# A change to a kernel

A Trainium2 kernel in raw Bass. Each change is traced through the code before it is run; then its result is given, and at the end why.

## The inputs

The reference program's inputs, by name, type and shape:

~~~text
x: float32 [16, 128, 256]
ctx_2048: float32 [16, 128, 256]
L0_attn_Wq: float32 [256, 256]
L0_attn_bq: float32 [256]
L0_attn_Wk: float32 [64, 256]
L0_attn_bk: float32 [64]
L0_attn_Wv: float32 [64, 256]
L0_attn_bv: float32 [64]
L0_attn_Wo: float32 [256, 256]
L0_attn_bo: float32 [256]
L0_attn_q_gain: float32 [16]
L0_xattn_time_decay: float32 [256]
L0_xattn_time_first: float32 [256]
L0_ffn_up_weight: float32 [1024, 256]
L0_ffn_down_weight: float32 [256, 1024]
L0_ffn_up_scale: float32 [1024]
L0_ffn_down_scale: float32 [256]
L0_ffn_output_scale: float32 [1]
~~~

## The kernel

This version passes the check below. Parts that the changes do not touch are left out, as marked.

~~~python
from contextlib import ExitStack
import numpy as np
import concourse.bass as bass
from concourse import mybir
ALU = mybir.AluOpType
ACT = mybir.ActivationFunctionType
F32 = mybir.dt.float32
F16 = mybir.dt.float16
BF16 = mybir.dt.bfloat16
I32 = mybir.dt.int32
AX_X = mybir.AxisListType.X
B, S, D = 16, 128, 256
H, KVH = 16, 4
HD = D // H
KVD = KVH * HD
NQK = H + KVH
QK = NQK * HD
DFF = 1024
T = 2
PAIRS = B // T
NC = D // 128
NJ = DFF // 128
E = D + 2 * KVD
REP = H // KVH
VW = 32
QTR = 32
BR = 96
HB = REP + 1
BLOCKS = T * HB + T
SEG = S + 1
MASKED = -1e30
RMS_EPS = 1.1920929e-07
LN_EPS = 1e-5
GAIN_LIMIT = 16.0
U_MAX = 60.0
U_MIN = -50.0
K_UP = 20.0
def build(nc, x, xT, ctxT, wqkv, biases, gains, wo, decay_in, first_in, up, down, up_s, down_s, out_s,
          rope_cos, rope_sin, ident_in, out):
    with ExitStack() as ctx:
        def sb(name, shape, dt=F32):
            return ctx.enter_context(nc.sbuf_tensor(name, shape, dt))
        def sem(name):
            return ctx.enter_context(nc.semaphore(name))
        banks = ctx.enter_context(nc.psum_tensor("banks", [128, 8, 512], F32))
        HID_N = 2
        XT_N = 4
        X_N = 3
        CTX_N = 2
        V_N = 4
        SQ_N = 1
        RSC_N = 2
        ROPE_N = 1
        ROT_N = 2
        QN_N = 2
        STACK_N = 3
        ROWS_N = 3
        PROBS_N = 3
        ATT_N = 1
        R1_N = 2
        X1_N = 2
        MV_N = 2
        KE_N = 2
        Z_N = 2
        X2_N = 3
        R3_N = 2
        OUT_N = 2
# ... lines 68 to 123 left out
        row_max = sb("row_max", [128, T * KVH, REP])
        shift = sb("shift", [128, S])
        probs = sb("probs", [128, PROBS_N, KVH, REP, S])
        prec = sb("prec", [128, T, H])
        att_un = sb("att_un", [128, T, REP, S])
        att = sb("att", [128, ATT_N, T, H, HD])
        attT_sb = sb("attT_sb", [128, NC, T, 128])
        r1 = sb("r1", [128, R1_N, T, D])
        x1 = sb("x1", [128, X1_N, T, D])
        stats = [sb(f"stats{n}", [128, MV_N, T, 3]) for n in range(3)]
        veps = [sb(f"veps{n}", [128, MV_N, T]) for n in range(3)]
        rstd = [sb(f"rstd{n}", [128, MV_N, T]) for n in range(3)]
        offset = [sb(f"offset{n}", [128, MV_N, T]) for n in range(3)]
        ke = sb("ke", [128, KE_N, NC, 2, T, SEG])
        state = sb("state", [128, 2 * NC * T * SEG + 1])
        ratio = sb("ratio", [128, NC, 2, T, S])
        newt = sb("newt", [128, NC, T, S])
        rec0 = sb("rec0", [128, NC, T, S])
        ny = sb("ny", [128, NC, T, S])
        z = sb("z", [128, Z_N, T, D])
        x2 = sb("x2", [128, X2_N, T, D])
        x2hi = sb("x2hi", [128, NC, T, S], F16)
        x2lo = sb("x2lo", [128, NC, T, S], F16)
        hid = sb("hid", [128, HID_N, 2, T * S])
        hid_hi = sb("hid_hi", [128, NJ, T * S], F16)
        hid_lo = sb("hid_lo", [128, NJ, T * S], F16)
        r3 = sb("r3", [128, R3_N, T, D])
        outb = sb("outb", [128, OUT_N, T, D])
        up_f = sb("up_f", [128, NC, DFF])
        dn_f = sb("dn_f", [128, NJ, D])
        tables = probs[:, 0].rearrange("p g j s -> p (g j s)")
        masked_f = tables[:, 0:4 * REP * QTR].rearrange("p (u j q) -> p u j q", u=4, j=REP)
        maskq_f = tables[:, 1024:1024 + REP * S].rearrange("p (j s) -> p j s", j=REP)
        later_f = probs[:, 1]
        spare = probs[0:BR, 2].rearrange("p g j s -> p (g j s)")
        bias_in = spare[:, 0:E + D]
        bias_rest = spare[:, E + D:2 * (E + D)]
        names = dict(
            qkv_mm=1, scores_mm=8, pv_mm=8, un_tr=2, attT_tr=1, wo_mm=1, x1T_tr=1, ny_tr=1, x2T_tr=1, up_mm=4, dn_mm=4,
            rows_mm=8, rows_max=8, max_tr=1, shift_done=1,
            v_out=1, sq_done=1, ssum_done=1, ln_rms=1, y0_done=1, ysq_done=1, vy_done=1, ny0_done=1,
            rscale_done=1, cos_done=1, sin_done=2, rot_done=1, qn_done=1, hi_done=1, lo_done=1, stack_done=2,
            probs_done=4, un_out=2, prec_done=1, att_done=1, attT_out=1,
            r1_done=1, ag1=1, ve1=1, rs1=1, x1_done=2,
            ek_done=2, kv_done=1, scan_done=1, ratio_done=2, ln_done=1, rec0_done=1, newt_done=1, guess_done=1,
            ny_done=1, z_done=1, ag2=1, ve2=1, rs2=1, x2_done=2,
            x2hi_done=1, x2lo_done=1, hid_done=8, hi0_done=1, hi1_done=1, hi2_done=1, hi3_done=1,
            lo0_done=1, lo1_done=1, lo2_done=1, lo3_done=1,
            o3_done=1, r3_done=1, ag3=1, ve3=1, rs3=1, out_done=2, of1=2, of2=2, of3=2, msq_done=1, vy3_done=1)
        ON = dict(
            qn_done="GGVVGGGV",
            hi_done="AGGGGAGA",
            lo_done="VGVVGGGG",
            stack_done="AVAAAAAA",
            kv_done="VGVVGVGG",
            newt_done="GGGVGGVG",
            guess_done="VVVGGVGV",
            lo2_done="GGGVGGVV",
            r3_done="GGVGVVVV")
        PJ = (0, 2, 4, 0, 2, 0, 6, 2)
        SC = (((2, 6), (2, 4)), ((0, 4), (2, 4)), ((6, 4), (0, 4)), ((2, 4), (6, 4)),
              ((0, 4), (0, 4)), ((4, 2), (2, 4)), ((6, 4), (6, 2)), ((2, 0), (4, 6)))
        PV = ((6, 7), (2, 3), (0, 1), (6, 7), (0, 1), (2, 3), (2, 3), (0, 1))
        AC = (6, 2, 0, 7, 0, 0, 5, 6)
        WO = (6, 2, 1, 6, 4, 4, 3, 3)
        X1 = (3, 6, 6, 6, 4, 2, 6, 5)
        YT = (0, 7, 0, 5, 3, 5, 3, 5)
        X2 = (7, 5, 6, 2, 7, 3, 7, 0)
        DN = (1, 4, 5, 6, 0, 1, 4, 6)
        UP = ((7, 6, 1, 0), (6, 5, 4, 7), (6, 2, 3, 4), (2, 4, 3, 3),
              (7, 2, 0, 1), (4, 7, 5, 6), (4, 7, 5, 6), (7, 5, 1, 7))
        IN_SBUF = ((0, 0, 1, 0), (0, 0, 1, 0), (0, 0, 1, 0), (0, 0, 1, 0),
                   (0, 0, 1, 0), (0, 0, 1, 0), (0, 0, 1, 0), (0, 0, 1, 0))
        LAST_IN_PSUM = (0, 0, 0, 0, 0, 0, 0, 1)
        WHOLE = ()
        FIRST = 2
        first_bank = banks[:, FIRST:FIRST + 2].rearrange("p b f -> p (b f)").bitcast(F16)
        sems = {n: sem(n) for n in names if n not in ON}
        sems.update({n + on: sem(n + on) for n in ON for on in sorted(set(ON[n]))})
        slots = dict(xT_in=XT_N, x_in=X_N, ctx_in=CTX_N, rows_in=ROWS_N, stored=OUT_N)
        moved = {n: [sem(f"{n}{k}") for k in range(slots[n])] for n in slots}
        project_in = [sem(f"project_in{c}") for c in range(NC)]
        first_xT_in = [sem(f"first_xT_in{c}") for c in range(NC)]
        idle_ready = sem("idle_ready")
        ident_half = sem("ident_half")
        first_tr = sem("first_tr")
        first_out = sem("first_out")
        bias_in_done = sem("bias_in_done")
        bias_out_in = sem("bias_out_in")
        bias_out_ready = sem("bias_out_ready")
        gains_in = sem("gains_in")
        rope_in = sem("rope_in")
        params_in = sem("params_in")
        wo_in = sem("wo_in")
        up_in = sem("up_in")
        down_in = sem("down_in")
        ident_done = sem("ident_done")
        bias_ones = sem("bias_ones")
        bias_ready = sem("bias_ready")
        eps_ready = sem("eps_ready")
        value_ready = sem("value_ready")
        masks_made = sem("masks_made")
        masks_ready = sem("masks_ready")
        pads_ready = sem("pads_ready")
        guard_ready = sem("guard_ready")
        gain_ready = sem("gain_ready")
        small_ready = sem("small_ready")
        rates_ready = sem("rates_ready")
        now_ready = sem("now_ready")
        decay_ready = sem("decay_ready")
        up_ready = sem("up_ready")
        dn_signs = sem("dn_signs")
        dn_ready = sem("dn_ready")
        def signal(name, p):
            return sems[name + ON[name][p]] if name in ON else sems[name]
        def done(eng, name, p, k=None):
            k = names[name] if k is None else k
            before = ON[name][:p].count(ON[name][p]) if name in ON else p
            eng.wait_ge(signal(name, p), before * names[name] + k)
        def turn(name, p):
            return p - 1 if name in ("rows_in", "xT_in") else p
        def arrival(name, p):
            return moved[name][turn(name, p) % slots[name]]
        def landed(eng, name, p):
            eng.wait_ge(arrival(name, p), 16 * (turn(name, p) // slots[name] + 1))
        def hidden(p, n):
            if n in WHOLE:
                return hid[:, p % HID_N]
            if IN_SBUF[p][n]:
                return hid[:, sum(IN_SBUF[q][n] for q in range(p)) % HID_N]
            return banks[:, UP[p][n]].rearrange("p (j s) -> p j s", j=2)
        def down_of(j):
            return dn_f[:, j] if j // 2 in WHOLE else dn_sb[:, j]
        def scaled(p):
            return banks[:, DN[p]].rearrange("p (t d) -> p t d", t=T) if LAST_IN_PSUM[p] else r3[:, p % R3_N]
        def alone(eng):
            eng.nop(nofuse=True)
# ... lines 261 to 264 left out
        PARAMS = 16 * len(params)
        ROPE_IN = 16 * len(rope_loads)
        GAINS = 7
        WARM = 8
        SMALL = 6
        MASKS = 8
        GUARDS = 3
# ... lines 272 to 274 left out
            def load_xT(p):
                sp.dma_start(xT_sb[:, p % XT_N], xT[p]).then_inc(arrival("xT_in", p), 16)
            def load_x(p):
                sp.dma_start(x_sb[:, p % X_N], x[p]).then_inc(arrival("x_in", p), 16)
            def load_ctx(p):
                sp.dma_start(ctxT_sb[:, p % CTX_N], ctxT[p]).then_inc(arrival("ctx_in", p), 16)
            def head_rows(p):
                done(sp, "stack_done", p)
                sp.dma_start_transpose(rows[:, p % ROWS_N], stack[:, p % STACK_N].rearrange("p b g r d -> p (b g r d)"))\
                    .then_inc(arrival("rows_in", p), 16)
            def store(p):
                done(sp, "out_done", p)
                sp.dma_start(out[p], outb[:, p % OUT_N]).then_inc(arrival("stored", p), 16)
# ... lines 288 to 365 left out
            def first_rows():
                done(pe, "stack_done", 0)
                pe.wait_ge(ident_half, 1)
                for b in range(BLOCKS):
                    mm = nc.tensor.transpose(first_bank[:, b * 128:(b + 1) * 128],
                                             stack[:, 0, b].rearrange("p g r d -> p (g r d)"), id_h[:])
                mm.then_inc(first_tr, 1)
            def rows_there(p):
                if p == 0:
                    pe.wait_ge(first_out, 2)
                else:
                    landed(pe, "rows_in", p)
# ... lines 378 to 422 left out
            def products(p, t):
                done(pe, "probs_done", p, 2 * (t + 1))
                if t == 0:
                    done(pe, "v_out", p)
                    if p == 0:
                        pe.wait_ge(value_ready, 1)
                for g in range(KVH):
                    r = VW * g
                    nc.tensor.matmul(banks[r:r + VW, PV[p][t], :], v_sb[:, p % V_N, t, g, :],
                                     probs[:, (T * p + t) % PROBS_N, g].rearrange("p j s -> p (j s)"),
                                     start=True, stop=True).then_inc(sems["pv_mm"], 1)
            def attention_to_tokens(p, t):
                done(pe, "un_out", p, t + 1)
                if p == 0 and t == 0:
                    pe.wait_ge(ident_done, 16)
                for j in range(REP):
                    mm = nc.tensor.transpose(banks[:, PV[p][t], j * 128:(j + 1) * 128], att_un[:, t, j, :], id_f[:])
                mm.then_inc(sems["un_tr"], 1)
            def attention_to_channels(p):
                done(pe, "att_done", p)
                a = att[:, p % ATT_N].rearrange("p t h d -> p t (h d)")
                for c in range(NC):
                    for t in range(T):
                        mm = nc.tensor.transpose(banks[:, AC[p], (2 * c + t) * 128:(2 * c + t + 1) * 128],
                                                 a[:, t, c * 128:(c + 1) * 128], id_f[:])
                mm.then_inc(sems["attT_tr"], 1)
            def project_out(p):
                done(pe, "attT_out", p)
                if p == 0:
                    pe.wait_ge(wo_in, 16)
                    pe.wait_ge(bias_out_ready, 4)
                nc.tensor.matmul(banks[:, WO[p]], ones_b[:], bias_rows[:, E:E + D].unsqueeze(1).to_broadcast([BR, T, D]),
                                 start=True, stop=False)
                for t in range(T):
                    for c in range(NC):
                        mm = nc.tensor.matmul(banks[:, WO[p], t * D:(t + 1) * D], attT_sb[:, c, t, :], wo_sb[:, c, :],
                                              start=False, stop=(t == T - 1 and c == NC - 1))
                mm.then_inc(sems["wo_mm"], 1)
            def x1_to_channels(p):
                done(pe, "x1_done", p)
                for c in range(NC):
                    for t in range(T):
                        mm = nc.tensor.transpose(banks[:, X1[p], (2 * c + t) * 128:(2 * c + t + 1) * 128],
                                                 x1[:, p % X1_N, t, c * 128:(c + 1) * 128], id_f[:])
                mm.then_inc(sems["x1T_tr"], 1)
            def mixed_to_tokens(p):
                done(pe, "ny_done", p)
                for t in range(T):
                    for c in range(NC):
                        mm = nc.tensor.transpose(banks[:, YT[p], t * D + c * 128:t * D + (c + 1) * 128], ny[:, c, t, :],
                                                 id_f[:])
                mm.then_inc(sems["ny_tr"], 1)
            def x2_to_channels(p):
                done(pe, "x2_done", p)
                for c in range(NC):
                    for t in range(T):
                        mm = nc.tensor.transpose(banks[:, X2[p], (2 * c + t) * 128:(2 * c + t + 1) * 128],
                                                 x2[:, p % X2_N, t, c * 128:(c + 1) * 128], id_f[:])
                mm.then_inc(sems["x2T_tr"], 1)
# ... lines 482 to 782 left out
        def _(act):
# ... lines 784 to 789 left out
            def masks():
                act.wait_ge(masks_made, 2)
                for u in range(4):
                    r = QTR * u
                    nc.scalar.activation(masked[r:r + QTR], masked_f[r:r + QTR, u], ACT.Copy).then_inc(masks_ready, 1)
                    nc.scalar.activation(later[r:r + QTR], later_f[r:r + QTR, u], ACT.Copy).then_inc(masks_ready, 1)
            def decay_rates():
                act.wait_ge(params_in, PARAMS)
                nc.scalar.activation(tdec2[:], tdec[:], ACT.Exp).then_inc(rates_ready, 1)
                act.wait_ge(rates_ready, 1)
                nc.scalar.activation(tdec[:], tdec2[:], ACT.Exp, scale=-1.0).then_inc(rates_ready, 1)
            def now_gains():
                act.wait_ge(small_ready, SMALL)
                nc.scalar.activation(now_gain[:], u_clip[:], ACT.Exp).then_inc(now_ready, 1)
            def up_signs():
                act.wait_ge(up_in, 16)
                nc.scalar.activation(up_sb[:], up_f[:], ACT.Sign).then_inc(up_ready, 1)
            def down_signs():
                act.wait_ge(down_in, 16)
                nc.scalar.activation(dn_f[:], dn_f[:], ACT.Sign).then_inc(dn_signs, 1)
            def down_weights():
                act.wait_ge(dn_signs, 1)
                act.wait_ge(small_ready, SMALL)
                for j in range(NJ):
                    nc.scalar.activation(down_of(j), dn_f[:, j], ACT.Copy, scale=ups_pow[:, j:j + 1]).then_inc(dn_ready, 1)
            def squares(p):
                done(act, "qkv_mm", p)
                nc.scalar.activation(sq[:, p % SQ_N].rearrange("p (t h) d -> p t (h d)", t=T), banks[:, PJ[p]:PJ[p] + T, 0:QK],
                                     ACT.Square, scale=HD ** -0.5).then_inc(sems["sq_done"], 1)
            def take_values(p):
                done(act, "qkv_mm", p)
                nc.scalar.activation(v_sb[:, p % V_N, :, :, 0:HD],
                                     banks[:, PJ[p]:PJ[p] + T, QK:E].rearrange("p t (g d) -> p t g d", g=KVH),
                                     ACT.Copy).then_inc(sems["v_out"], 1)
            def mean_log(p):
                done(act, "ssum_done", p)
                if p == 0:
                    act.wait_ge(eps_ready, 3)
                nc.scalar.activation(lnms[:], ssum[:], ACT.Ln, bias=rms_eps[:, 0:1]).then_inc(sems["ln_rms"], 1)
            def first_root(p):
                done(act, "ln_rms", p)
                nc.scalar.activation(y0[:], lnms[:], ACT.Exp, scale=-0.5).then_inc(sems["y0_done"], 1)
            def high_heads(p):
                done(act, "qn_done", p)
                nc.scalar.activation(stack[:, p % STACK_N, 0:T * HB, :, 0, :].rearrange("p b g d -> p (b g) d"),
                                     qn[:, p % QN_N], ACT.Copy).then_inc(signal("hi_done", p), 1)
            def swap_keys(p):
                done(act, "lo_done", p)
                done(act, "hi_done", p)
                k = stack[:, p % STACK_N, 0:T * HB].rearrange("p (t b) g r d -> p t b g r d", t=T)[:, :, REP]
                for to, of in ((0, 1), (1, 0)):
                    nc.scalar.activation(stack[:, p % STACK_N, T * HB:BLOCKS, :, to, :], k[:, :, :, of, :], ACT.Copy)\
                        .then_inc(signal("stack_done", p), 1)
            def first_rows_out():
                act.wait_ge(first_tr, 1)
                half = 8
                nc.scalar.activation(rows[:, 0, 0:half].rearrange("p b s -> p (b s)"), first_bank[:, 0:half * 128], ACT.Copy)\
                    .then_inc(first_out, 1)
            def exps(p, t, h):
                done(act, "scores_mm", p, KVH * (t + 1))
                b = SC[p][t][h]
                nc.scalar.activation(probs[:, (T * p + t) % PROBS_N, 2 * h:2 * h + 2].rearrange("p n j s -> p n (j s)"),
                                     banks[:, b:b + 2], ACT.Exp).then_inc(sems["probs_done"], 1)
            def take_products(p, t):
                done(act, "pv_mm", p, KVH * (t + 1))
                nc.scalar.activation(att_un[:, t].rearrange("p j s -> p (j s)"), banks[:, PV[p][t]], ACT.Copy)\
                    .then_inc(sems["un_out"], 1)
            def take_channels(p):
                done(act, "attT_tr", p)
                nc.scalar.activation(attT_sb[:].rearrange("p c t s -> p (c t s)"), banks[:, AC[p]], ACT.Copy)\
                    .then_inc(sems["attT_out"], 1)
            def keys(p):
                done(act, "x1T_tr", p)
                if p == 0:
                    act.wait_ge(small_ready, SMALL)
                for c in range(NC):
                    nc.scalar.activation(ke[:, p % KE_N, c, 1, :, 0:S], banks[:, X1[p], c * T * S:(c + 1) * T * S]
                                         .rearrange("p (t s) -> p t s", t=T), ACT.Exp, bias=k_bias[:, c:c + 1])\
                        .then_inc(sems["ek_done"], 1)
            def log_den(p):
                done(act, "ratio_done", p)
                nc.scalar.activation(newt[:], ratio[:, :, 1], ACT.Ln).then_inc(sems["ln_done"], 1)
            def first_rec(p):
                done(act, "ln_done", p)
                nc.scalar.activation(rec0[:], newt[:], ACT.Exp, scale=-1.0).then_inc(sems["rec0_done"], 1)
            def high_x2(p):
                done(act, "x2T_tr", p)
                nc.scalar.activation(x2hi[:].rearrange("p c t s -> p (c t s)"), banks[:, X2[p]], ACT.Copy)\
                    .then_inc(sems["x2hi_done"], 1)
            def relu(p, n):
                done(act, "up_mm", p, n + 1)
                if p == 0 and n == 0:
                    act.wait_ge(small_ready, SMALL)
                for s in range(2):
                    j = 2 * n + s
                    nc.scalar.activation(hidden(p, n)[:, s], banks[:, UP[p][n], s * T * S:(s + 1) * T * S],
                                         ACT.Relu, scale=ups_man[:, j:j + 1]).then_inc(sems["hid_done"], 1)
            def high_bits(p, n):
                done(act, "hid_done", p, 2 * n + 2)
                nc.scalar.activation(hid_hi[:, 2 * n:2 * n + 2], hidden(p, n), ACT.Copy)\
                    .then_inc(signal(f"hi{n}_done", p), 1)
            def normed(n, p):
                done(act, f"rs{n + 1}", p)
                done(act, f"of{n + 1}", p)
                rows_of, to, name = ((r1[:, p % R1_N], x1[:, p % X1_N], "x1_done"), (z[:, p % Z_N], x2[:, p % X2_N], "x2_done"),
                                     (r3[:, p % R3_N], outb[:, p % OUT_N], "out_done"))[n]
                for t in range(T):
                    nc.scalar.activation(to[:, t], rows_of[:, t, :], ACT.Identity, bias=offset[n][:, p % MV_N, t:t + 1],
                                         scale=rstd[n][:, p % MV_N, t:t + 1]).then_inc(signal(name, p), 1)
            masks()
            squares(0)
# ... lines 901 to 1115 left out
            high_bits(6, 1)
            done(act, "r3_done", 4)
            normed(1, 7)
            done(act, "lo2_done", 5)
# ... lines 1120 to 1140 left out
        @block.gpsimd
        def _(pool):
            def small_tables():
                nc.gpsimd.memset(half_neg[:], -0.5).then_inc(eps_ready, 1)
                nc.gpsimd.memset(rms_eps[:], RMS_EPS).then_inc(eps_ready, 1)
                nc.gpsimd.memset(zero[:], 0.0).then_inc(eps_ready, 1)
            def value_ones():
                nc.gpsimd.memset(v_sb[:].rearrange("p n t g d -> p (n t g) d")[:, :, HD:VW], 1.0).then_inc(value_ready, 1)
            def mask_tables():
                pool.wait_ge(eps_ready, 3)
                nc.gpsimd.affine_select(out=tables[:, 0:512], in_=zero[:].to_broadcast([128, 512]),
                                        compare_op=ALU.is_ge, fill=pool.to_reg(MASKED),
                                        base=-1, pattern=[[QTR, 4], [0, REP], [1, QTR]], channel_multiplier=-1)\
                    .then_inc(masks_made, 1)
                nc.gpsimd.affine_select(out=later_f.rearrange("p u h s -> p (u h s)"), in_=zero[:].to_broadcast([128, 16 * S]),
                                        compare_op=ALU.is_ge, fill=pool.to_reg(1.0),
                                        base=0, pattern=[[-QTR, 4], [QTR, 4], [-1, S]], channel_multiplier=1)\
                    .then_inc(masks_made, 1)
            def scan_pads():
                nc.gpsimd.memset(ke[:].rearrange("p b c a t s -> p (b c a t) s")[:, :, S:SEG], 0.0).then_inc(pads_ready, 1)
                nc.gpsimd.memset(state[:, 0:1], 0.0).then_inc(pads_ready, 1)
                nc.gpsimd.memset(shift[:], 0.0).then_inc(pads_ready, 1)
            def half_identity():
                pool.wait_ge(ident_done, 16)
                nc.gpsimd.tensor_copy(id_h[:], id_f[:]).then_inc(ident_half, 1)
            def split_out_biases():
                pool.wait_ge(bias_out_in, 16)
                rows_of, rest, to = bias_in[:, E:E + D], bias_rest[:, E:E + D], bias_rows[:, E:E + D]
                nc.gpsimd.tensor_copy(to, rows_of).then_inc(bias_out_ready, 1)
                pool.wait_ge(bias_out_ready, 1)
                nc.gpsimd.tensor_tensor(rest, rows_of, to, ALU.subtract).then_inc(bias_out_ready, 1)
                pool.wait_ge(bias_out_ready, 2)
                nc.gpsimd.tensor_copy(to[0:64], rest[0:64]).then_inc(bias_out_ready, 1)
                pool.wait_ge(bias_out_ready, 3)
                nc.gpsimd.tensor_tensor(to[0:32], rest[0:32], to[0:32], ALU.subtract).then_inc(bias_out_ready, 1)
            def guard_tables():
                pool.wait_ge(pads_ready, 3)
                pool.wait_ge(ident_done, 16)
                nc.gpsimd.affine_select(out=maskq_f.rearrange("p j s -> p (j s)"), in_=zero[:].to_broadcast([128, REP * S]),
                                        compare_op=ALU.is_ge, fill=pool.to_reg(MASKED),
                                        base=0, pattern=[[0, REP], [-1, S]], channel_multiplier=1)\
                    .then_inc(guard_ready, 1)
                nc.gpsimd.tensor_copy(id_b[:], id_f[:]).then_inc(guard_ready, 1)
                pool.wait_ge(guard_ready, 2)
                nc.gpsimd.tensor_copy(maskq_sb[:], maskq_f).then_inc(guard_ready, 1)
            def decays():
                pool.wait_ge(rates_ready, 2)
                for c in range(NC):
                    nc.gpsimd.tensor_copy(dec_sb[:, c].rearrange("p a t s -> p (a t s)"),
                                          tdec[:, c:c + 1].to_broadcast([128, 2 * T * SEG])).then_inc(decay_ready, 1)
                pool.wait_ge(decay_ready, 2)
                nc.gpsimd.memset(dec_sb[:].rearrange("p c a t s -> p (c a t) s")[:, :, S:SEG], 0.0).then_inc(decay_ready, 1)
            def inverse_root(n, p):
                done(pool, f"ag{n + 1}", p)
                if p == 0 and n == 0:
                    pool.wait_ge(eps_ready, 3)
                alone(pool)
                nc.gpsimd.tensor_scalar(veps[n][:, p % MV_N], stats[n][:, p % MV_N, :, 2], 1.0 / D, LN_EPS, ALU.mult, ALU.add)\
                    .then_inc(sems[f"ve{n + 1}"], 1)
            def root(n, p):
                done(pool, f"ve{n + 1}", p)
                nc.gpsimd.tensor_tensor(rstd[n][:, p % MV_N], veps[n][:, p % MV_N], half_neg[:], ALU.pow)\
                    .then_inc(sems[f"rs{n + 1}"], 1)
            def scale_heads(p):
                done(pool, "rscale_done", p)
                done(pool, "rot_done", p)
                nc.gpsimd.tensor_tensor(qn[:, p % QN_N], rot[:, p % ROT_N], rscale[:, p % RSC_N].unsqueeze(2)
                                        .to_broadcast([128, T * NQK, HD]), ALU.mult).then_inc(signal("qn_done", p), 1)
            def high_heads(p):
                done(pool, "qn_done", p)
                nc.gpsimd.tensor_copy(stack[:, p % STACK_N, 0:T * HB, :, 0, :].rearrange("p b g d -> p (b g) d"),
                                      qn[:, p % QN_N]).then_inc(signal("hi_done", p), 1)
            def low_heads(p):
                done(pool, "hi_done", p)
                heads = stack[:, p % STACK_N, 0:T * HB].rearrange("p b g r d -> p (b g) r d")
                nc.gpsimd.tensor_tensor(heads[:, :, 1], qn[:, p % QN_N], heads[:, :, 0], ALU.subtract)\
                    .then_inc(signal("lo_done", p), 1)
            def keys_by_context(p):
                landed(pool, "ctx_in", p)
                done(pool, "ek_done", p)
                k = ke[:, p % KE_N]
                nc.gpsimd.tensor_tensor(k[:, :, 0, :, 0:S], k[:, :, 1, :, 0:S], ctxT_sb[:, p % CTX_N], ALU.mult)\
                    .then_inc(signal("kv_done", p), 1)
            def den_by_rec(p):
                done(pool, "rec0_done", p)
                nc.gpsimd.tensor_tensor(newt[:], ratio[:, :, 1], rec0[:], ALU.mult).then_inc(signal("newt_done", p), 1)
            def num_by_rec(p):
                done(pool, "rec0_done", p)
                nc.gpsimd.tensor_tensor(ratio[:, :, 0], ratio[:, :, 0], rec0[:], ALU.mult).then_inc(signal("guess_done", p), 1)
            def low_bits(p, n):
                done(pool, f"hi{n}_done", p)
                nc.gpsimd.tensor_tensor(hid_lo[:, 2 * n:2 * n + 2], hidden(p, n),
                                        hid_hi[:, 2 * n:2 * n + 2], ALU.subtract).then_inc(signal(f"lo{n}_done", p), 1)
            def add_out(p):
                done(pool, "o3_done", p)
                nc.gpsimd.tensor_tensor(r3[:, p % R3_N], r3[:, p % R3_N], x2[:, p % X2_N], ALU.add)\
                    .then_inc(signal("r3_done", p), 1)
            nc.gpsimd.memset(idle[:], 0.0).then_inc(idle_ready, 1)
            small_tables()
            mask_tables()
            value_ones()
            scan_pads()
            half_identity()
            split_out_biases()
            guard_tables()
            scale_heads(0)
            scale_heads(1)
            high_heads(1)
            low_heads(1)
            high_heads(2)
            high_heads(3)
            scale_heads(4)
            decays()
            inverse_root(0, 0)
            high_heads(4)
            low_heads(4)
            root(0, 0)
            inverse_root(0, 1)
            scale_heads(5)
            root(0, 1)
            low_heads(5)
            den_by_rec(0)
            scale_heads(6)
            inverse_root(0, 2)
            high_heads(6)
            root(0, 2)
            low_heads(6)
            inverse_root(1, 0)
            root(1, 0)
            keys_by_context(1)
            den_by_rec(1)
            low_bits(0, 2)
            low_heads(7)
            inverse_root(0, 3)
            den_by_rec(2)
            inverse_root(1, 1)
            root(1, 1)
            inverse_root(0, 4)
            root(0, 3)
            root(0, 4)
            add_out(0)
            inverse_root(1, 2)
            root(1, 2)
            keys_by_context(4)
            inverse_root(0, 5)
            root(0, 5)
            low_bits(1, 2)
            num_by_rec(3)
            add_out(1)
            den_by_rec(4)
            inverse_root(1, 3)
            num_by_rec(4)
            root(1, 3)
            inverse_root(2, 0)
            inverse_root(2, 1)
            low_bits(2, 2)
            inverse_root(0, 6)
            root(2, 0)
            root(0, 6)
            root(2, 1)
            inverse_root(1, 4)
            den_by_rec(5)
            root(1, 4)
            inverse_root(0, 7)
            root(0, 7)
            inverse_root(2, 2)
            root(2, 2)
            keys_by_context(6)
            inverse_root(1, 5)
            root(1, 5)
            keys_by_context(7)
            num_by_rec(6)
            low_bits(4, 2)
            add_out(3)
            inverse_root(1, 6)
            root(1, 6)
            den_by_rec(7)
            low_bits(5, 2)
            inverse_root(1, 7)
            root(1, 7)
            inverse_root(2, 3)
            root(2, 3)
            inverse_root(2, 4)
            root(2, 4)
            inverse_root(2, 5)
            root(2, 5)
            inverse_root(2, 6)
            root(2, 6)
            inverse_root(2, 7)
            root(2, 7)
        @block.vector
        def _(dve):
            nc.vector.memset(ones_b[:], 0.0).then_inc(bias_ones, 1)
            dve.wait_ge(bias_ones, 1)
            for r in (0, 32, 64):
                nc.vector.memset(ones_b[r:r + 1], 1.0).then_inc(bias_ones, 1)
            def split(a, b, landing, ready):
                dve.wait_ge(landing, 16)
                nc.vector.tensor_copy(bias_rows[:, a:b], bias_in[:, a:b]).then_inc(ready, 1)
                dve.wait_ge(ready, 1)
                nc.vector.tensor_tensor(bias_rest[:, a:b], bias_in[:, a:b], bias_rows[:, a:b], ALU.subtract).then_inc(ready, 1)
                dve.wait_ge(ready, 2)
                nc.vector.tensor_copy(bias_rows[0:64, a:b], bias_rest[0:64, a:b]).then_inc(ready, 1)
                dve.wait_ge(ready, 3)
                nc.vector.tensor_tensor(bias_rows[0:32, a:b], bias_rest[0:32, a:b], bias_rows[0:32, a:b], ALU.subtract)\
                    .then_inc(ready, 1)
            def split_biases():
                split(0, E, bias_in_done, bias_ready)
            def gains_constants():
                nc.vector.memset(gain_b[:], -0.5).then_inc(gain_ready, 1)
                dve.wait_ge(gains_in, 16)
                nc.vector.tensor_tensor(gain_sq[:], gain_in[:], gain_in[:], ALU.mult).then_inc(gain_ready, 1)
                dve.wait_ge(gain_ready, 2)
                nc.vector.tensor_reduce(gain_top[:], gain_sq[:], AX_X, ALU.max).then_inc(gain_ready, 1)
                nc.vector.tensor_scalar(gain_b[:, :, 0:H], gain_in[:].unsqueeze(1).to_broadcast([128, T, H]),
                                        -0.5 * HD ** -0.5, None, ALU.mult).then_inc(gain_ready, 1)
                dve.wait_ge(gain_ready, 4)
                nc.vector.tensor_scalar(small_f[:], gain_top[:], GAIN_LIMIT * GAIN_LIMIT, None, ALU.is_le)\
                    .then_inc(gain_ready, 1)
                dve.wait_ge(gain_ready, 5)
                nc.vector.tensor_scalar(flags[:, 0:1], small_f[:], 0.5, None, ALU.is_gt).then_inc(gain_ready, 1)
                nc.vector.tensor_scalar(flags[:, 1:2], small_f[:], 0.5, None, ALU.is_lt).then_inc(gain_ready, 1)
            def small_constants():
                dve.wait_ge(params_in, PARAMS)
                nc.vector.tensor_scalar(u_clip[:], tfirst[:], U_MAX, U_MIN, ALU.min, ALU.max).then_inc(small_ready, 1)
                nc.vector.tensor_scalar(ups_pow[:].bitcast(I32), ups_sb[:].bitcast(I32), 0x7F800000, None,
                                        ALU.bitwise_and).then_inc(small_ready, 1)
                nc.vector.tensor_scalar(ups_man[:].bitcast(I32), ups_sb[:].bitcast(I32), -0x7F800001, 0x3F800000,
                                        ALU.bitwise_and, ALU.bitwise_or).then_inc(small_ready, 1)
                nc.vector.tensor_scalar(dsc_b[:], dsc_b[:], osc_b[:, 0:1], None, ALU.mult).then_inc(small_ready, 1)
                dve.wait_ge(small_ready, 4)
                nc.vector.tensor_scalar(u_rest[:], u_clip[:], -1.0, K_UP, ALU.mult, ALU.add).then_inc(small_ready, 1)
                dve.wait_ge(small_ready, 5)
                nc.vector.tensor_scalar(k_bias[:], u_rest[:], K_UP, None, ALU.min).then_inc(small_ready, 1)
            def row_maxima(p):
                a = SC[p][0][0]
                for n in range(T * KVH):
                    done(dve, "rows_mm", p, n + 1)
                    nc.vector.tensor_reduce(row_max[:, n], banks[:, a].rearrange("p (j s) -> p j s", j=REP), AX_X,
                                            ALU.max).then_inc(sems["rows_max"], 1)
                done(dve, "max_tr", p)
                nc.vector.tensor_scalar(shift[0:T * H], banks[0:T * H, a + 1, 0:S], -1.0, None, ALU.mult)\
                    .then_inc(sems["shift_done"], 1)
            def head_sums(p):
                done(dve, "sq_done", p)
                nc.vector.tensor_reduce(ssum[:], sq[:, p % SQ_N], AX_X, ALU.add).then_inc(sems["ssum_done"], 1)
            def newton_rms(p):
                done(dve, "y0_done", p)
                if p == 0:
                    dve.wait_ge(gain_ready, GAINS)
                nc.vector.tensor_tensor(ysq[:], y0[:], y0[:], ALU.mult).then_inc(signal("ysq_done", p), 1)
                done(dve, "ysq_done", p)
                nc.vector.scalar_tensor_tensor(vy[:], ssum[:], RMS_EPS, ysq[:], ALU.add, ALU.mult)\
                    .then_inc(signal("vy_done", p), 1)
                done(dve, "vy_done", p)
                nc.vector.scalar_tensor_tensor(ny0[:], vy[:], 3.0, y0[:], ALU.subtract, ALU.mult)\
                    .then_inc(signal("ny0_done", p), 1)
                done(dve, "ny0_done", p)
                nc.vector.tensor_tensor(rscale[:, p % RSC_N], ny0[:], gain_b[:].rearrange("p t h -> p (t h)"), ALU.mult)\
                    .then_inc(signal("rscale_done", p), 1)
            def rope_sines(p):
                done(dve, "qkv_mm", p)
# ... lines 1403 to 1408 left out
                half = HD // 2
                for to, of in ((0, half), (half, 0)):
                    s = sin_sb[:, to:to + half].unsqueeze(1).unsqueeze(1).to_broadcast([128, T, NQK, half])
                    nc.vector.tensor_tensor(to_rows[:, :, :, to:to + half], q[:, :, :, of:of + half], s, ALU.mult)\
                        .then_inc(sems["sin_done"], 1)
            def rope_cosines(p):
                done(dve, "sin_done", p)
                q = banks[:, PJ[p]:PJ[p] + T, 0:QK].rearrange("p t (h d) -> p t h d", d=HD)
                nc.vector.tensor_tensor(q, q, cos_sb[:].unsqueeze(1).unsqueeze(1).to_broadcast([128, T, NQK, HD]), ALU.mult)\
                    .then_inc(sems["cos_done"], 1)
            def rope_sum(p):
                done(dve, "cos_done", p)
                done(dve, "sin_done", p)
                nc.vector.tensor_tensor(rot[:, p % ROT_N].rearrange("p (t h) d -> p t (h d)", t=T),
                                        banks[:, PJ[p]:PJ[p] + T, 0:QK],
                                        rope_b[:, p % ROPE_N].rearrange("p (t h) d -> p t (h d)", t=T), ALU.add)\
                    .then_inc(sems["rot_done"], 1)
            def first_rows_out():
                dve.wait_ge(first_tr, 1)
                half = 8
                nc.vector.tensor_copy(rows[:, 0, half:BLOCKS].rearrange("p b s -> p (b s)"),
                                      first_bank[:, half * 128:BLOCKS * 128]).then_inc(first_out, 1)
            def scale_heads(p):
                done(dve, "rscale_done", p)
                done(dve, "rot_done", p)
                nc.vector.tensor_tensor(qn[:, p % QN_N], rot[:, p % ROT_N], rscale[:, p % RSC_N].unsqueeze(2)
                                        .to_broadcast([128, T * NQK, HD]), ALU.mult).then_inc(signal("qn_done", p), 1)
            def low_heads(p):
                done(dve, "hi_done", p)
                heads = stack[:, p % STACK_N, 0:T * HB].rearrange("p b g r d -> p (b g) r d")
                nc.vector.tensor_tensor(heads[:, :, 1], qn[:, p % QN_N], heads[:, :, 0], ALU.subtract)\
                    .then_inc(signal("lo_done", p), 1)
            def swap_keys(p):
                done(dve, "lo_done", p)
                done(dve, "hi_done", p)
                k = stack[:, p % STACK_N, 0:T * HB].rearrange("p (t b) g r d -> p t b g r d", t=T)[:, :, REP]
                for to, of in ((0, 1), (1, 0)):
                    nc.vector.tensor_copy(stack[:, p % STACK_N, T * HB:BLOCKS, :, to, :], k[:, :, :, of, :])\
                        .then_inc(signal("stack_done", p), 1)
            def attend_norm(p):
                done(dve, "un_tr", p)
                o = banks[:, PV[p][0]:PV[p][0] + T].rearrange("p t (j g d) -> p (t j) g d", j=REP, g=KVH)
                nc.vector.reciprocal(prec[:].rearrange("p t (j g) -> p (t j) g", j=REP), o[:, :, :, HD])\
                    .then_inc(sems["prec_done"], 1)
                done(dve, "prec_done", p)
                nc.vector.tensor_tensor(att[:, p % ATT_N].rearrange("p t (j g) d -> p (t j) g d", j=REP), o[:, :, :, 0:HD],
                                        prec[:].rearrange("p t (j g) -> p (t j) g", j=REP).unsqueeze(3)
                                        .to_broadcast([128, T * REP, KVH, HD]), ALU.mult).then_inc(sems["att_done"], 1)
            def residual(p):
                done(dve, "wo_mm", p)
                landed(dve, "x_in", p)
                nc.vector.tensor_tensor(r1[:, p % R1_N].rearrange("p t d -> p (t d)"), banks[:, WO[p]],
                                        x_sb[:, p % X_N].rearrange("p t d -> p (t d)"), ALU.add).then_inc(sems["r1_done"], 1)
            def moments(n, p):
                done(dve, ("r1_done", "z_done", "r3_done")[n], p)
                rows_of = (r1[:, p % R1_N], z[:, p % Z_N], r3[:, p % R3_N])[n]
                nc.vector.bn_stats(stats[n][:, p % MV_N].rearrange("p t k -> p (t k)"), rows_of.rearrange("p t d -> p d t"))\
                    .then_inc(sems[f"ag{n + 1}"], 1)
            def offsets(n, p):
                done(dve, f"rs{n + 1}", p)
                nc.vector.scalar_tensor_tensor(offset[n][:, p % MV_N], stats[n][:, p % MV_N, :, 1], -1.0, rstd[n][:, p % MV_N],
                                               ALU.mult, ALU.mult).then_inc(signal(f"of{n + 1}", p), T)
            def normed(n, p):
                done(dve, f"rs{n + 1}", p)
                rows_of, to, name = ((r1[:, p % R1_N], x1[:, p % X1_N], "x1_done"), (z[:, p % Z_N], x2[:, p % X2_N], "x2_done"),
                                     (r3[:, p % R3_N], outb[:, p % OUT_N], "out_done"))[n]
                for t in range(T):
                    nc.vector.tensor_scalar(to[:, t], rows_of[:, t, :], stats[n][:, p % MV_N, t, 1:2], rstd[n][:, p % MV_N, t:t + 1],
                                            ALU.subtract, ALU.mult).then_inc(signal(name, p), 1)
            W = NC * T * SEG
            def scan(p):
                done(dve, "kv_done", p)
                if p == 0:
                    dve.wait_ge(decay_ready, 3)
                    dve.wait_ge(pads_ready, 3)
                nc.vector.tensor_tensor_scan(state[:, 1:2 * W + 1], dec_sb[:].rearrange("p c a t s -> p (c a t s)"),
                                             ke[:, p % KE_N].rearrange("p c a t s -> p (c a t s)"), 0.0, ALU.mult, ALU.add)\
                    .then_inc(sems["scan_done"], 1)
            def mix(p):
                done(dve, "scan_done", p)
                if p == 0:
                    dve.wait_ge(now_ready, 1)
                for c in range(NC):
                    nc.vector.scalar_tensor_tensor(
                        ratio[:, c].rearrange("p a t s -> p (a t) s"),
                        ke[:, p % KE_N, c].rearrange("p a t s -> p (a t) s")[:, :, 0:S], now_gain[:, c:c + 1],
                        state[:, 0:2 * W].rearrange("p (c n s) -> p c n s", c=NC, s=SEG)[:, c, :, 0:S],
                        ALU.mult, ALU.add).then_inc(sems["ratio_done"], 1)
            def keys_by_context(p):
                landed(dve, "ctx_in", p)
                done(dve, "ek_done", p)
                k = ke[:, p % KE_N]
                nc.vector.tensor_tensor(k[:, :, 0, :, 0:S], k[:, :, 1, :, 0:S], ctxT_sb[:, p % CTX_N], ALU.mult)\
                    .then_inc(signal("kv_done", p), 1)
            def den_by_rec(p):
                done(dve, "rec0_done", p)
                nc.vector.tensor_tensor(newt[:], ratio[:, :, 1], rec0[:], ALU.mult).then_inc(signal("newt_done", p), 1)
            def num_by_rec(p):
                done(dve, "rec0_done", p)
                nc.vector.tensor_tensor(ratio[:, :, 0], ratio[:, :, 0], rec0[:], ALU.mult).then_inc(signal("guess_done", p), 1)
            def refine(p):
                done(dve, "newt_done", p)
                done(dve, "guess_done", p)
                nc.vector.scalar_tensor_tensor(ny[:], newt[:], 2.0, ratio[:, :, 0], ALU.subtract, ALU.mult)\
                    .then_inc(sems["ny_done"], 1)
            def add_mixed(p):
                done(dve, "ny_tr", p)
                done(dve, "x1_done", p)
                nc.vector.tensor_tensor(z[:, p % Z_N].rearrange("p t d -> p (t d)"), x1[:, p % X1_N].rearrange("p t d -> p (t d)"),
                                        banks[:, YT[p]], ALU.subtract).then_inc(sems["z_done"], 1)
            def low_x2(p):
                done(dve, "x2hi_done", p)
                nc.vector.tensor_tensor(x2lo[:].rearrange("p c t s -> p (c t s)"), banks[:, X2[p]],
                                        x2hi[:].rearrange("p c t s -> p (c t s)"), ALU.subtract)\
                    .then_inc(sems["x2lo_done"], 1)
            def low_bits(p, n):
                done(dve, f"hi{n}_done", p)
                nc.vector.tensor_tensor(hid_lo[:, 2 * n:2 * n + 2], hidden(p, n),
                                        hid_hi[:, 2 * n:2 * n + 2], ALU.subtract).then_inc(signal(f"lo{n}_done", p), 1)
            def scale_out(p):
                done(dve, "dn_mm", p)
                nc.vector.tensor_tensor(scaled(p), banks[:, DN[p]].rearrange("p (t d) -> p t d", t=T),
                                        dsc_b[:].unsqueeze(1).to_broadcast([128, T, D]), ALU.mult)\
                    .then_inc(sems["o3_done"], 1)
            def add_out(p):
                done(dve, "o3_done", p)
                nc.vector.tensor_tensor(r3[:, p % R3_N], scaled(p), x2[:, p % X2_N], ALU.add)\
                    .then_inc(signal("r3_done", p), 1)
            split_biases()
            gains_constants()
# ... lines 1539 to 1725 left out
            done(dve, "ratio_done", 6)
            scan(7)
            low_x2(5)
            low_bits(4, 0)
            den_by_rec(6)
            normed(2, 1)
            refine(6)
            done(dve, "out_done", 1)
            scale_out(3)
            low_bits(4, 1)
            add_mixed(6)
            moments(1, 6)
            mix(7)
            low_bits(4, 3)
            moments(2, 3)
            offsets(1, 6)
            low_bits(5, 0)
            low_bits(5, 1)
            num_by_rec(7)
            refine(7)
            low_x2(6)
            landed(dve, "stored", 0)
            normed(2, 2)
            add_mixed(7)
            done(dve, "out_done", 2)
            scale_out(4)
            moments(1, 7)
            low_bits(5, 3)
            add_out(4)
            offsets(1, 7)
            low_bits(6, 0)
            moments(2, 4)
            landed(dve, "stored", 1)
            normed(2, 3)
            low_bits(6, 1)
            low_x2(7)
            done(dve, "out_done", 3)
            scale_out(5)
            add_out(5)
            low_bits(6, 2)
            low_bits(6, 3)
            moments(2, 5)
            landed(dve, "stored", 2)
            normed(2, 4)
            low_bits(7, 0)
            done(dve, "out_done", 4)
            scale_out(6)
            low_bits(7, 1)
            low_bits(7, 2)
            add_out(6)
            low_bits(7, 3)
            landed(dve, "stored", 3)
            normed(2, 5)
            moments(2, 6)
            scale_out(7)
            done(dve, "out_done", 5)
            add_out(7)
            moments(2, 7)
            landed(dve, "stored", 4)
            normed(2, 6)
            landed(dve, "stored", 5)
            normed(2, 7)
def kernel(x, ctx_2048, L0_attn_Wq, L0_attn_bq, L0_attn_Wk, L0_attn_bk, L0_attn_Wv, L0_attn_bv, L0_attn_Wo,
           L0_attn_bo, L0_attn_q_gain, L0_xattn_time_decay, L0_xattn_time_first, L0_ffn_up_weight,
           L0_ffn_down_weight, L0_ffn_up_scale, L0_ffn_down_scale, L0_ffn_output_scale):
    import concourse.bacc as bacc
    from concourse.bass_utils import run_bass_kernel_spmd
    def a(v):
        return np.asarray(v)
    order = np.arange(H).reshape(KVH, REP).transpose(1, 0).reshape(H)
    wq = a(L0_attn_Wq).reshape(H, HD, D)[order].reshape(D, D)
    bq = a(L0_attn_bq).reshape(H, HD)[order].reshape(D)
    def chunked(w):
        return np.ascontiguousarray(w.reshape(-1, 128, w.shape[1]).transpose(1, 0, 2))
    def to_channels(v):
        return np.ascontiguousarray(a(v).reshape(PAIRS, T, S, NC, 128).transpose(0, 4, 3, 1, 2))
    inv_freq = (np.float32(1.0) / np.float32(10000.0) ** (np.arange(0, HD, 2, dtype=np.float32) / np.float32(HD)))
    freqs = np.outer(np.arange(S, dtype=np.float32), inv_freq.astype(np.float32)).astype(np.float32)
    cos, sin = np.cos(freqs), np.sin(freqs)
    arrays = {
        "x": np.ascontiguousarray(a(x).reshape(PAIRS, T, S, D).transpose(0, 2, 1, 3)),
        "xT": to_channels(x),
        "ctxT": to_channels(ctx_2048),
        "wqkv": chunked(np.concatenate([wq, a(L0_attn_Wk), a(L0_attn_Wv)]).T),
        "biases": np.concatenate([bq, a(L0_attn_bk), a(L0_attn_bv), a(L0_attn_bo)]),
        "gains": a(L0_attn_q_gain)[order],
        "wo": chunked(a(L0_attn_Wo).T.reshape(H, HD, D)[order].reshape(D, D)),
        "decay_in": np.ascontiguousarray(a(L0_xattn_time_decay).reshape(NC, 128).T),
        "first_in": np.ascontiguousarray(a(L0_xattn_time_first).reshape(NC, 128).T),
        "up": chunked(a(L0_ffn_up_weight).T),
        "down": chunked(a(L0_ffn_down_weight).T),
        "up_s": np.ascontiguousarray(a(L0_ffn_up_scale).reshape(NJ, 128).T),
        "down_s": a(L0_ffn_down_scale),
        "out_s": a(L0_ffn_output_scale),
        "rope_cos": np.concatenate([cos, cos], 1).astype(np.float32),
        "rope_sin": np.concatenate([sin, -sin], 1).astype(np.float32),
        "ident_in": np.eye(128, dtype=np.float32),
    }
    nc = bacc.Bacc("TRN2", target_bir_lowering=False, num_devices=1)
    args = [nc.dram_tensor(f"{n}_dram", v.shape, F32, kind="ExternalInput").ap() for n, v in arrays.items()]
    result = nc.dram_tensor("out_dram", (PAIRS, S, T, D), F32, kind="ExternalOutput").ap()
    build(nc, *args, result)
    r = run_bass_kernel_spmd(nc, [{f"{n}_dram": v for n, v in arrays.items()}], core_ids=[0])
    got = r.results[0]["out_dram"]
    return np.ascontiguousarray(got.reshape(PAIRS, S, T, D).transpose(0, 2, 1, 3)).reshape(B, S, D)
~~~

## The check

Each version is built for the chip and then run in the instruction-level simulator with its race detector on. The run must end, and the outputs must be finite and agree with the reference within bounds. A version can fail by a data race, a semaphore race, a deadlock, NaN or inf, wrong values, a read of memory that it has not written, or a refusal by the build. The simulator fills memory that was never written with NaN and refuses most reads of bytes that still belong to an earlier tile.

## Change 1, to the kernel above

~~~diff
--- before.py
+++ after.py
@@ -1326,7 +1326,6 @@
             root(2, 5)
             inverse_root(2, 6)
             root(2, 6)
-            inverse_root(2, 7)
             root(2, 7)
         @block.vector
         def _(dve):
@@ -1464,6 +1463,10 @@
                 rows_of = (r1[:, p % R1_N], z[:, p % Z_N], r3[:, p % R3_N])[n]
                 nc.vector.bn_stats(stats[n][:, p % MV_N].rearrange("p t k -> p (t k)"), rows_of.rearrange("p t d -> p d t"))\
                     .then_inc(sems[f"ag{n + 1}"], 1)
+            def variances(n, p):
+                done(dve, f"ag{n + 1}", p)
+                nc.vector.tensor_scalar(veps[n][:, p % MV_N], stats[n][:, p % MV_N, :, 2], 1.0 / D, LN_EPS, ALU.mult, ALU.add)\
+                    .then_inc(sems[f"ve{n + 1}"], 1)
             def offsets(n, p):
                 done(dve, f"rs{n + 1}", p)
                 nc.vector.scalar_tensor_tensor(offset[n][:, p % MV_N], stats[n][:, p % MV_N, :, 1], -1.0, rstd[n][:, p % MV_N],
@@ -1781,6 +1784,7 @@
             done(dve, "out_done", 5)
             add_out(7)
             moments(2, 7)
+            variances(2, 7)
             landed(dve, "stored", 4)
             normed(2, 6)
             landed(dve, "stored", 5)
~~~

### Trace

1. The diff, hunk by hunk.
- Pool list: `inverse_root(2, 7)` goes, and with it that call's wait on `ag3`, its `alone(pool)` nop, its write of `veps[2][:, 1]` and its `ve3` increment. `root(2, 7)` stays.
- DVE helper: `variances(n, p)` is defined. It waits for `ag{n+1}`, writes `veps[n]` from the third column of `stats[n]`, and increments `sems["ve3"]` for n=2.
- DVE list: `variances(2, 7)` goes between `moments(2, 7)` and `landed(dve, "stored", 4)`.

2. Operands. `veps[2][:, 7 % 2]` is a [128, 2] fp32 SBUF tile, and `stats[2][:, 1, :, 2]` is [128, 2] with step 3. The scalars are immediates, and the ALU pair is the one the Pool call used. There is one SBUF tensor input and no PSUM, so DVE may run it. No space is added.

3. Does the new instruction read `stats` after the write? `moments(2, 7)` is the previous DVE instruction, and the Trainium skill's VectorE page warns that the pipeline drain alone does not make a same-engine read after write safe. `done(dve, "ag3", 7)` waits for `ag3 >= 7*1 + 1 = 8`, the increment of that very `bn_stats`. Closed.

4. Is slot 1 of `veps[2]` free? Its previous reader is `root(2, 5)` on Pool, which increments `rs3` to 6. DVE passes `normed(2, 5)`, whose `done(dve, "rs3", 5)` waits for `rs3 >= 6`, before `variances(2, 7)`. The write of `inverse_root(2, 5)` lies before that root. Closed.

5. Does `root(2, 7)` see the new value? It waits for `ve3 >= 8`. In total there are seven Pool increments (p=0 to 6) and one from DVE, so 8 requires all of them. Then `rs3` reaches 8 and `normed(2, 7)` can run. There is no cycle: `variances(2, 7)` waits only on `ag3`, and nothing before it on DVE waits for `rs3` of p=6 or 7. The count closes for the last wait.

6. What about the earlier waits on the same semaphore? `ve3` is not in `ON`, so `signal("ve3", p)` is one semaphore for both engines. First trip: `root(2, 0)` waits for 1, with `inverse_root(2, 0)` and `(2, 1)` both on Pool. Middle trip: `root(2, 3)` waits for 4. At both, DVE cannot yet have incremented: `variances(2, 7)` follows `normed(2, 5)`, which needs `rs3 >= 6`, hence `root(2, 5)` and the waits through 6.

7. The wait for 7. `root(2, 6)` waits for `ve3 >= 7`, meant to be met by `inverse_root(2, 6)`. When `rs3 = 6`, `ve3` is 6. Is the DVE increment held behind the seventh Pool increment? After `normed(2, 5)` DVE runs `moments(2, 6)` (`ag3` = 7), `scale_out(7)` (`dn_mm`), `done(dve, "out_done", 5)`, `add_out(7)` (`o3_done`), `moments(2, 7)` (`r3_done`) and `variances(2, 7)` (`ag3 >= 8`).

8. None of those waits names `ve3`, or `rs3` at 7. `out_done` for p=5 comes from `normed(2, 5)`, needing only `rs3` 6. `dn_mm` for p=7 depends on the pair's FFN, whose printed chain reaches Pool through `root(1, 7)`, listed before `inverse_root(2, 3)`. The PE body of the down projection is left out; no printed line links it to `inverse_root(2, 6)`. The first DVE wait that would cover it is `rs3 >= 7` in `normed(2, 6)`, placed after `variances(2, 7)`.

9. So `inverse_root(2, 6)` on Pool and `variances(2, 7)` on DVE are unordered, and either can take `ve3` from 6 to 7. If DVE comes first, `root(2, 6)` passes while the Pool write of `veps[2][:, 0]` may be unfinished. Does Pool program order cover that? The Trainium skill's programming-independent rule on GPSIMD is that completion gates whatever waits on the semaphore and does not hold back the next Pool instruction, so issue order does not make the count unambiguous.

10. Remaining place: the removed `alone(pool)` nop belonged only to the removed tensor_scalar; `root(2, 7)` keeps its own wait. Nothing else relied on it.

11. Weighing. Slots, operands and the final total hold. The fault is that `ve3 >= 7` can be met by two different increments from unordered engines. A usual schedule probably gives correct values, because `inverse_root(2, 6)` can start right after `moments(2, 6)`, but the detector judges ordering. The possible stale read of `veps` is a consequence of that wait. The forecast is a semaphore race.

Verdict before the run: it fails with a semaphore race (chance of passing: 5 in 100).

### Result

The version failed with a semaphore race.

~~~text
SemaphoreRace: DVE (I-5749) increments semaphore 160:ve3 from 7 to 8 and is not ordered after Pool (I-4941)'s wait for it >= 7, which can be met by Pool (I-4939) (incremented it to 7) and also by this update: on hardware the wait may pass after either.
~~~

## Trying a fix

Step 9 found it: the DVE update of `ve3` (I-5749) is `variances(2, 7)`, I-4941 is `root(2, 6)` waiting for 7, and I-4939 is `inverse_root(2, 6)`. The update needs an edge from that root, which `rs3 >= 7` supplies.

~~~diff
--- before.py
+++ after.py
@@ -1785,4 +1785,5 @@
             add_out(7)
             moments(2, 7)
+            done(dve, "rs3", 6)
             variances(2, 7)
             landed(dve, "stored", 4)
~~~

`rs3` reaches 7 only when `root(2, 6)` completes, after its wait for `ve3 >= 7`, so the DVE update to 8 is ordered behind that wait and all earlier ones. No cycle appears: that root needs `ag3` at 7, which `moments(2, 6)` has already supplied. `normed(2, 6)` makes the same `rs3` wait soon afterwards. Counts and space stay as they were; the small risk is a second fault hidden by the first. Chance of passing: 95 in 100.

The patched version passed the check.

The run confirms that waiting for `rs3 >= 7` before `variances(2, 7)` cures the race; the patched version was not run on a chip. "The update needs an edge from that root" is too strong: an edge from `inverse_root(2, 6)`, by a DVE wait for `ve3 >= 7`, would also do. The chosen wait gives up the overlap of `variances(2, 7)` with `root(2, 6)`. The change is kept whole, and no other printed place needs mending.

## Why change 1 failed

The message reports that the DVE increment of `ve3` could meet the wait of `root(2, 6)` for 7 in place of the increment of `inverse_root(2, 6)`. An increment that a wait did not count is safe when it is ordered after that wait, or after the increments that the wait counted; this one was ordered after neither.

Before the change all eight `ve3` increments came from Pool, in queue order, and `root(2, 6)` stood before `inverse_root(2, 7)`.

Harm on a chip is unclear. An early pass leaves `root(2, 6)` unguarded against `inverse_root(2, 6)`, but both cover 128 partitions from 0, so each core reads its own share. The GPSIMD page's stale-read warning concerns a different core's partitions. Not run on a chip.

The trace in hindsight. Steps 7 to 9 decided it, and they hold. Recounted: `ag3 >= 8` in step 3, `rs3 >= 6` in step 4, seven Pool increments plus one in step 5, and `ve3` at 6 when `rs3` reaches 6, since `inverse_root(2, 6)` waits for `ag3` 7, which DVE makes only after `normed(2, 5)`. Step 8 rested partly on the left-out PE down projection; the message confirms that it supplies no order. The possible stale `veps` read, which step 11 draws from step 9, is not supported by the page cited there, because that page speaks of another core's partitions. The patched version does not raise that doubt: its DVE increment comes after `root(2, 6)` has completed, so only Pool increments can meet that root's wait.

To carry over. When one trip of a counted producer moves to another engine, check that its increment on the shared semaphore is ordered after every earlier wait it could meet, or after the increments which that wait counted, not only that the final total agrees.
